# A change to a kernel

A Trainium2 kernel in raw Bass. Each change is traced through the code before it is run; then its result is given, and at the end why.

## The inputs

From the reference program:

~~~python
kernel_name = 'mk_xattn_seq_d4_seqx_r8_bd66a8'
~~~

The reference program's inputs, by name, type and shape:

~~~text
x: float32 [2, 256, 256]
ctx_2048: float32 [2, 512, 256]
mask_BxS2_ik0: int32 [2, 512]
mask_BxS2_bf1: bool [2, 512]
L0_xattn_q_w: float32 [256, 256]
L0_xattn_q_b: float32 [256]
L0_xattn_kv_w: float32 [256, 512]
L0_xattn_kv_b: float32 [512]
L0_xattn_out_w: float32 [256, 256]
L0_xattn_out_b: float32 [256]
L0_xattn_postnorm_w: float32 [256]
L0_xattn_mlp_w1: float32 [256, 1024]
L0_xattn_mlp_b1: float32 [1024]
L0_xattn_mlp_w2: float32 [1024, 256]
L0_xattn_mlp_b2: float32 [256]
L1_xattn_ln1_scale: float32 [256]
L1_xattn_ln1_offset: float32 [256]
L1_xattn_wq1: float32 [256, 2048]
L1_xattn_bq1: float32 [2048]
L1_xattn_wk1: float32 [256, 2048]
L1_xattn_bk1: float32 [2048]
L1_xattn_wv1: float32 [256, 2048]
L1_xattn_bv1: float32 [2048]
L1_xattn_wo1: float32 [2048, 256]
L1_xattn_bo1: float32 [256]
L1_xattn_bias_k1: float32 [1, 1, 16, 128]
L1_xattn_bias_v1: float32 [1, 1, 16, 128]
L1_xattn_ln2_scale: float32 [256]
L1_xattn_ln2_offset: float32 [256]
L1_xattn_wq2: float32 [256, 2048]
L1_xattn_bq2: float32 [2048]
L1_xattn_wk2: float32 [256, 2048]
L1_xattn_bk2: float32 [2048]
L1_xattn_wv2: float32 [256, 2048]
L1_xattn_bv2: float32 [2048]
L1_xattn_wo2: float32 [2048, 256]
L1_xattn_bo2: float32 [256]
L1_xattn_bias_k2: float32 [1, 1, 16, 128]
L1_xattn_bias_v2: float32 [1, 1, 16, 128]
L1_xattn_ln_mlp_scale: float32 [256]
L1_xattn_ln_mlp_offset: float32 [256]
L1_xattn_w_fc1: float32 [256, 1024]
L1_xattn_b_fc1: float32 [1024]
L1_xattn_w_fc2: float32 [1024, 256]
L1_xattn_b_fc2: float32 [256]
L2_xattn_Wq: float32 [256, 256]
L2_xattn_Wk: float32 [256, 256]
L2_xattn_Wv: float32 [256, 256]
L2_xattn_Wo: float32 [256, 256]
L2_xattn_ln_gamma: float32 [256]
L2_xattn_ln_beta: float32 [256]
L2_xattn_gate: float32 [1]
L3_xattn_ln1_w: float32 [256]
L3_xattn_ln1_b: float32 [256]
L3_xattn_q_w: float32 [256, 256]
L3_xattn_q_b: float32 [256]
L3_xattn_k_w: float32 [256, 256]
L3_xattn_k_b: float32 [256]
L3_xattn_v_w: float32 [256, 256]
L3_xattn_v_b: float32 [256]
L3_xattn_cproj_w: float32 [256, 256]
L3_xattn_cproj_b: float32 [256]
L3_xattn_ln2_w: float32 [256]
L3_xattn_ln2_b: float32 [256]
L3_xattn_fc_w: float32 [256, 1024]
L3_xattn_fc_b: float32 [1024]
L3_xattn_proj_w: float32 [1024, 256]
L3_xattn_proj_b: float32 [256]
~~~

## The kernel

This version passes the check below. Parts that the changes do not touch are left out, as marked.

~~~python
from contextlib import ExitStack
import numpy as np
import concourse.bass as bass
from concourse import mybir
F32 = mybir.dt.float32
F32R = mybir.dt.float32r
I32 = mybir.dt.int32
U8 = mybir.dt.uint8
ALU = mybir.AluOpType
ACT = mybir.ActivationFunctionType
AX = mybir.AxisListType
P = 128
B = 2
Q = 256
S = 512
D = 256
KT = D // P
ROWS = B * Q
RT = ROWS // P
# ... lines 20 to 30 left out
class Ring:
    def __init__(self, banks, sem, name):
        self.banks = banks
        self.n = len(banks)
        self.full = sem(f"{name}_full")
        self.hi_done = sem(f"{name}_hi_done")
        self.free = [sem(f"{name}_free{i}") for i in range(self.n)]
    def bank(self, job):
        return self.banks[job % self.n]
    def wait_bank(self, pe, job):
        if job >= self.n:
            pe.wait_ge(self.free[job % self.n], job // self.n)
    def wait_evacuated(self, engine, job):
        engine.wait_ge(self.free[job % self.n], job // self.n + 1)
    def freed_by(self, job):
        return self.free[job % self.n]
# ... lines 47 to 60 left out
def row_statistics(nc, link, rows, tiles, stats, moments, shifted, eps, centred):
    for t in range(tiles):
        last = nc.vector.bn_stats(stats[:, t, :], rows[:, t, :])
# ... lines 64 to 66 left out
        last = nc.vector.bn_aggr(moments[:, t, :], stats[:, t, :])
        if t == tiles - 1:
            link(last)
    if not centred:
        link(nc.vector.tensor_tensor(shifted[:, 0:tiles], moments[:, 0:tiles, 0], moments[:, 0:tiles, 0], ALU.mult))
# ... lines 72 to 74 left out
class Phase:
# ... lines 76 to 85 left out
    def sb(self, name, shape, dt=F32):
        return self.ctx.enter_context(self.nc.sbuf_tensor(f"{self.name}_{name}", shape, dt))
    def hilo(self, name, shape):
        return self.sb(name + "_hi", shape, F32R), self.sb(name + "_lo", shape, F32R)
    def psum(self, n, name="bank"):
        return [self.ctx.enter_context(self.nc.psum_tensor(f"{self.name}_{name}{i}", [P, 512], F32)) for i in range(n)]
    def sem(self, name):
        self.sems.append(self.nc.alloc_semaphore(f"{self.name}_{name}"))
        return self.sems[-1]
    def ring(self, banks):
        return Ring(banks, self.sem, "ring")
    def block(self):
        return self.ctx.enter_context(self.nc.Block())
def transpose_context(nc, io, keep):
    with Phase(nc, "prep") as ph:
        ctx_rows = ph.sb("ctx_rows", [P, CT, D])
        ring = ph.ring(ph.psum(4))
        loaded, cleared, ident_ready = ph.sem("loaded"), ph.sem("cleared"), ph.sem("ident_ready")
# ... lines 104 to 127 left out
        def _(act):
            for job, (to, _, kt, t0) in enumerate(jobs):
                act.wait_ge(ring.full, job + 1)
                nc.scalar.copy(to[0][:, kt, t0 * P:t0 * P + 512], ring.bank(job)[:, :]).then_inc(ring.hi_done, 1)
        @block.vector
        def _(dve):
            for job, (to, _, kt, t0) in enumerate(jobs):
                dve.wait_ge(ring.hi_done, job + 1)
                nc.vector.tensor_tensor(to[1][:, kt, t0 * P:t0 * P + 512], ring.bank(job)[:, :],
                                        raw(to[0][:, kt, t0 * P:t0 * P + 512]), ALU.subtract).then_inc(ring.freed_by(job), 1)
def narrow_attention(nc, io, keep, cfg):
    name, nk, queries, sources = cfg["name"], cfg["nk"], cfg["queries"], cfg["keys"]
    nkt = nk // P
    extra = nk - S
    quads = H // 4
    units = B * quads
    HEADS = units * 4
    OCTETS = B * KT
    STACKS = 3
    LAG = 8
    MAX_ROW = 49
    with Phase(nc, name) as ph:
        w_qkv = ph.sb("w_qkv", [P, 2, 3, 512], F32R)
        w_out = ph.sb("w_out", [P, 2, 2, 512], F32R)
        bias = ph.sb("bias", [P, 8])
        out_bias = ph.sb("out_bias", [P, D])
        gate = ph.sb("gate", [P, 1])
        q_parts = ph.sb("q_parts", [P, 2, KT, ROWS], F32R)
        qT = [q_parts[:, part, :, :] for part in range(2)]
        k_parts = ph.sb("k_parts", [P, 2 * KT * B * nk], F32R)
        kT = [k_parts[:, :].rearrange("p (s k n) -> p s k n", s=2, k=KT)[:, part, :, :] for part in range(2)]
        v = ph.sb("v", [P, B * nkt, H * 32])
        k_stack = [ph.sb("k_stack", [P, 4, nk], F32R),
                   w_qkv[:, :, :, :].rearrange("p s i n -> p (s i n)")[:, 0:4 * nk].rearrange("p (t n) -> p t n", t=4),
                   k_parts[:, 0:4 * nk].rearrange("p (t n) -> p t n", t=4)]
        q_stack = [ph.sb(f"q_stack{i}", [P, 8, Q], F32R)[:, :, :] for i in range(2)]
        q_stack.append(k_parts[:, 4 * nk:4 * nk + 8 * Q].rearrange("p (e n) -> p e n", e=8))
        WSLOTS = 6
        weights = ph.sb("weights", [P, WSLOTS, nkt * Q])
        flat = weights[:, :, :].rearrange("p s n -> p (s n)")
        stage = flat[:, 0:5 * 512].rearrange("p (i n) -> p i n", i=5)
        mask_raw = flat[0:1, 5 * 512:5 * 512 + B * S].bitcast(cfg["mask_dtype"])[:, 0:B * S]
        if cfg["bias_values"]:
            wide_wo = [ph.sb("wide_wo", [P, H, D])[:, :, :],
                       flat[:, 5 * 512 + B * S:5 * 512 + B * S + H * D].rearrange("p (h n) -> p h n", h=H)]
            wide_cols = ph.sb("wide_cols", [P, 2, 4, H])
            spread = ph.sb("spread", [P, 2, H, H])
            wide_loaded, spread_clear, spread_ready = ph.sem("wide_loaded"), ph.sem("spread_clear"), ph.sem("spread_ready")
        GROUPS = HEADS // 4
# ... lines 177 to 183 stand in the diff
        ring = ph.ring(ph.psum(2))
        pass1 = Ring(ph.psum(3, "max"), ph.sem, "pass1")
        pass2 = Ring(ph.psum(3, "exp"), ph.sem, "pass2")
        q_dram = nc.dram_tensor(f"{name}_q_dram", [2, D, ROWS], F32).ap()
        k_dram = nc.dram_tensor(f"{name}_k_dram", [2, D, B * nk], F32).ap()
        mask_dram = nc.dram_tensor(f"{name}_mask_dram", [1, B, nk], F32).ap()
        constants_dram = nc.dram_tensor(f"{name}_constants_dram", [1, 2, Q], F32).ap()
        max_dram = nc.dram_tensor(f"{name}_max_dram", [GROUPS, 8, P], F32).ap()
        written = [ph.sem(f"written{i}") for i in range(KT)]
        loaded, small_loaded = [ph.sem(f"loaded{i}") for i in range(5)], ph.sem("small_loaded")
        q_scaled, w_hi, w_lo = ph.sem("q_scaled"), ph.sem("w_hi"), ph.sem("w_lo")
        padded, cleared = ph.sem("padded"), [ph.sem(f"cleared{i}") for i in range(STACKS)]
        mask_ready, gate_ready, bias_ready, dve_done = ph.sem("mask_ready"), ph.sem("gate_ready"), ph.sem("bias_ready"), ph.sem("dve_done")
        selector_ready = ph.sem("selector_ready")
# ... lines 198 to 204 stand in the diff
        wo = [w_out[:, part, :, :].rearrange("p s (g n) -> p (s g) n", g=2) for part in range(2)]
        q_jobs = [(mt,) for mt in range(KT)]
        k_jobs = [(mt, b, c0, n) for mt in range(KT) for b in range(B) for c0, n in ([(0, S)] + ([(S, extra)] if extra else []))]
        v_jobs = [(b, 2 * i) for b in range(B) for i in range(nkt // 2)]
        k0 = len(q_jobs)
        v0 = k0 + len(k_jobs)
        m0 = v0 + len(v_jobs)
        u0 = m0 + (1 if cfg["bias_values"] else 0)
        def key_source(part, kt, b, c0, n):
            src, per = (sources[0], S) if c0 < S else (sources[1], extra)
            at = b * per + (c0 if c0 < S else c0 - S)
            return src[part][:, kt, at:at + n]
# ... lines 217 to 224 stand in the diff
        o0 = u0 + len(order)
        pieces1 = 2 + (1 if extra else 0)
        pieces2 = nkt // 2
        def wait_jobs(engine, some_ring, end):
            for job in range(end - some_ring.n, end):
                some_ring.wait_evacuated(engine, job)
        @block.sync
        def _(sp):
            for i in range(5):
                sp.dma_start(stage[:, i, :], io[cfg["w"]][:, i, :]).then_inc(loaded[i], 16)
                if i == 0:
                    sp.dma_start(bias[:, :], io[cfg["bias"]]).then_inc(small_loaded, 16)
                    sp.dma_start(mask_raw[:, :], io[cfg["mask"]]).then_inc(small_loaded, 16)
                    sp.dma_start(gate[:, :], io[cfg["gate"]].partition_broadcast(P)).then_inc(small_loaded, 16)
                    sp.dma_start(out_bias[:, :], io[cfg["out_bias"]].partition_broadcast(P)).then_inc(small_loaded, 16)
            if cfg["bias_values"]:
                for i in range(2):
                    sp.dma_start(wide_cols[:, i, :, :], io[f"L1_cols{i + 1}"]).then_inc(wide_loaded, 16)
                    sp.dma_start(wide_wo[i], io[f"L1_wo{i + 1}"].rearrange("(h p) n -> p h n", p=P)).then_inc(wide_loaded, 16)
            for kt in range(KT):
                ring.wait_evacuated(sp, kt)
                k_last = k0 + (kt + 1) * len(k_jobs) // KT - 1
                ring.wait_evacuated(sp, k_last)
                for part in range(2):
                    rows = slice(kt * P, (kt + 1) * P)
                    sp.dma_start(q_dram[part, rows, :], raw(qT[part][:, kt, :])).then_inc(written[kt], 16)
# ... lines 251 to 256 left out
            for o in range(OCTETS):
# ... lines 258 to 263 left out
                for a in range(2):
                    for c, (kp, qp) in enumerate(((0, 0), (0, 1), (1, 0))):
                        row = 64 * a + 16 * c
                        for to, of, at, n in ((k_stack[r][row:row + 16, :, :], k_dram[kp], b * nk, nk),
                                              (q_stack[r][row:row + 16, a:8:2, :], q_dram[qp], b * Q, Q)):
                            heads = of[kt * P:(kt + 1) * P, at:at + n].rearrange("(t a r) n -> a r t n", a=2, r=DN)[a]
                            sp.dma_start(raw(to), heads).then_inc(stack_loaded[r], 16)
                    row = 64 * a + 48
                    sp.dma_start(raw(k_stack[r][row:row + 1, :, :]),
                                 mask_dram[0:1, b:b + 1, :].broadcast_to([1, 4, nk])).then_inc(stack_loaded[r], 16)
                    sp.dma_start(raw(q_stack[r][row:row + 2, a:8:2, :]),
                                 constants_dram[0].rearrange("c (o n) -> c o n", o=1).broadcast_to([2, 4, Q])).then_inc(stack_loaded[r], 16)
        stack_dmas = 16
        @block.gpsimd
        def _(pool):
            nc.gpsimd.memset(v[:, :, :], 0.0).then_inc(padded, 1)
            for c in range(2):
                nc.gpsimd.memset(raw(constants[:, c, :]), 1.0 - c).then_inc(padded, 1)
            if cfg["bias_values"]:
                nc.gpsimd.memset(spread[:, :, :, :], 0.0).then_inc(spread_clear, 1)
            pool.wait_ge(padded, 3)
            nc.gpsimd.memset(v[:, :, :].rearrange("p c (h i) -> p c h i", h=H)[:, :, :, DN:DN + 1], 1.0).then_inc(padded, 1)
            for r in range(STACKS):
                if r == 1:
                    pool.wait_ge(ring.full, u0)
                if r == 2:
                    pool.wait_ge(written[0], 96)
                    pool.wait_ge(written[1], 64)
                nc.gpsimd.memset(raw(q_stack[r]), 0.0).then_inc(cleared[r], 1)
                pool.wait_ge(cleared[r], 1)
# ... lines 294 to 299 stand in the diff
                pool.dma_start(max_dram[k], raw(max_rows[:, k % 2, :])).then_inc(max_written[k], 16)
                pool.wait_ge(max_written[k], 16)
                for a in range(2):
                    row = 64 * a + MAX_ROW
# ... lines 304 to 309 stand in the diff
                pe.wait_ge(w_lo, 1)
                ring.wait_bank(pe, job)
                for kt in range(KT):
                    last = product3(nc, ring.bank(job)[:, :], [t[:, kt, mt * P:(mt + 1) * P] for t in wq],
                                    [t[:, kt, :] for t in queries], kt == 0, kt == KT - 1)
                last.then_inc(ring.full, 1)
            for i, (mt, b, c0, n) in enumerate(k_jobs):
                job = k0 + i
                pe.wait_ge(w_lo, 2)
                ring.wait_bank(pe, job)
                for kt in range(KT):
                    last = product3(nc, ring.bank(job)[:, 0:n], [t[:, kt, mt * P:(mt + 1) * P] for t in wk],
                                    [key_source(part, kt, b, c0, n) for part in range(2)], kt == 0, kt == KT - 1)
                last.then_inc(ring.full, 1)
            for i, (b, t0) in enumerate(v_jobs):
                job = v0 + i
                pe.wait_ge(w_lo, 3)
                ring.wait_bank(pe, job)
                for t in range(2):
                    for kt in range(KT):
                        last = product3(nc, ring.bank(job)[:, t * D:(t + 1) * D],
                                        [key_source(part, kt, b, (t0 + t) * P, P) for part in range(2)],
                                        [t_[:, kt, :] for t_ in wv], kt == 0, kt == KT - 1)
                last.then_inc(ring.full, 1)
            if cfg["bias_values"]:
                pe.wait_ge(spread_ready, 1)
# ... lines 336 to 342 left out
                octet, e = divmod(g, 8)
                r = octet % STACKS
                if e == 0:
                    pe.wait_ge(stack_loaded[r], 16 * stack_dmas * (octet // STACKS + 1))
                for qt in range(2):
                    pass1.wait_bank(pe, pieces1 * g + qt)
                    nc.tensor.matmul(pass1.bank(pieces1 * g + qt)[:, :], q_stack[r][:, e, qt * P:(qt + 1) * P],
                                     k_stack[r][:, e // 2, 0:S], start=True, stop=True).then_inc(pass1.full, 1)
                if extra:
                    job = pieces1 * g + 2
                    pass1.wait_bank(pe, job)
                    for qt in range(2):
                        last = nc.tensor.matmul(pass1.bank(job)[:, qt * extra:(qt + 1) * extra], q_stack[r][:, e, qt * P:(qt + 1) * P],
                                                k_stack[r][:, e // 2, S:nk], start=True, stop=True)
                    last.then_inc(pass1.full, 1)
            def shifted_scores(t):
                octet, e = divmod(t, 8)
                r = octet % STACKS
                if e % 4 == 0:
                    pe.wait_ge(max_loaded[t // 4], 32)
                for c in range(pieces2):
                    job = pieces2 * t + c
                    pass2.wait_bank(pe, job)
                    for half in range(2):
                        kt = 2 * c + half
                        last = nc.tensor.matmul(pass2.bank(job)[:, half * Q:(half + 1) * Q],
# ... lines 369 to 378 stand in the diff
                    else:
                        wait_jobs(pe, pass1, pieces1 * 4 * (n + 1))
                    last = nc.tensor.transpose(ring.bank(job)[0:8, 0:P], neg_max[:, n % 2, :], keep["ident"][:, :])
# ... lines 382 to 388 stand in the diff
                                                    weights[:, (4 * n + j) % WSLOTS, kt * Q:(kt + 1) * Q],
                                                    start=kt == 0, stop=kt == nkt - 1)
                else:
# ... lines 392 to 410 stand in the diff
            for t in range(RT):
                job = o0 + t
                ring.wait_bank(pe, job)
                for quad in range(quads):
                    last = product3(nc, ring.bank(job)[:, 0:D], [x[:, quad, t * P:(t + 1) * P] for x in attended],
                                    [x[:, quad, :] for x in wo], quad == 0, quad == quads - 1)
                last.then_inc(ring.full, 1)
        def unit_part(n, part):
            b, quad = divmod(n, quads)
            return attended[part][:, quad, b * Q:(b + 1) * Q]
        @block.scalar
        def _(act):
            act.wait_ge(q_scaled, 1)
            for i in range(5):
                act.wait_ge(loaded[i], 16)
                nc.scalar.copy(w[0][i], stage[:, i, :]).then_inc(w_hi, 1)
            act.wait_ge(small_loaded, 64)
            if cfg["gated"]:
                nc.scalar.activation(gate[:, :], gate[:, :], ACT.Tanh).then_inc(gate_ready, 1)
            act.wait_ge(bias_ready, 1)
            for job in range(len(q_jobs)):
                act.wait_ge(ring.full, job + 1)
                nc.scalar.activation(qT[0][:, job, :], ring.bank(job)[:, :], ACT.Identity,
                                     bias=bias[:, job:job + 1]).then_inc(ring.hi_done, 1)
            for i, (mt, b, c0, n) in enumerate(k_jobs):
                job = k0 + i
                act.wait_ge(ring.full, job + 1)
                nc.scalar.activation(kT[0][:, mt, b * nk + c0:b * nk + c0 + n], ring.bank(job)[:, 0:n], ACT.Identity,
                                     bias=bias[:, 2 + mt:3 + mt]).then_inc(ring.hi_done, 1)
            act.wait_ge(padded, 4)
            for i, (b, t0) in enumerate(v_jobs):
                job = v0 + i
                act.wait_ge(ring.full, job + 1)
                for t in range(2):
                    last = nc.scalar.copy(v[:, b * nkt + t0 + t, :].rearrange("p (h d) -> p h d", h=H)[:, :, 0:DN],
                                          ring.bank(job)[:, t * D:(t + 1) * D].rearrange("p (h d) -> p h d", h=H))
                last.then_inc(ring.freed_by(job), 1)
            if cfg["bias_values"]:
                act.wait_ge(ring.full, m0 + 1)
                nc.scalar.copy(keep["bias_values"][:, :, :].rearrange("h i n -> h (i n)"),
                               ring.bank(m0)[0:H, 0:2 * D]).then_inc(ring.freed_by(m0), 1)
            def products_out(n):
                job = job_of["v", n]
                act.wait_ge(ring.full, job + 1)
# ... lines 455 to 460 stand in the diff
                                     bias=bias[:, 4 + n % quads:5 + n % quads]).then_inc(high_ready, 1)
            act.wait_ge(written[0], 96)
            for t in range(HEADS):
                for c in range(pieces2):
                    job = pieces2 * t + c
# ... lines 466 to 476 stand in the diff
            link = Chain(dve, dve_done)
            dve.wait_ge(loaded[0], 16)
            nc.vector.tensor_scalar(stage[:, 0, :], stage[:, 0, :], cfg["scale"], None, ALU.mult).then_inc(q_scaled, 1)
            for i in range(5):
                dve.wait_ge(w_hi, i + 1)
                nc.vector.tensor_tensor(w[1][i], stage[:, i, :], raw(w[0][i]), ALU.subtract).then_inc(w_lo, 1)
            dve.wait_ge(small_loaded, 64)
            nc.vector.tensor_scalar(bias[:, 0:2], bias[:, 0:2], cfg["scale"], None, ALU.mult).then_inc(bias_ready, 1)
            if extra:
                link(nc.vector.memset(raw(mask_row[:, :, S:nk]), 0.0))
            nc.vector.tensor_scalar(mask_row[0:1, :, 0:S], mask_raw[0:1, :].rearrange("o (b s) -> o b s", b=B), 0.0, MASKED,
                                    ALU.is_equal, ALU.mult).then_inc(mask_ready, 1)
            dve.wait_ge(bias_ready, 1)
            def low(job, nth, out, col, n):
                dve.wait_ge(ring.hi_done, nth + 1)
                nc.vector.scalar_tensor_tensor(out[1], ring.bank(job)[:, 0:n], bias[:, col:col + 1], raw(out[0]),
                                               ALU.add, ALU.subtract).then_inc(ring.freed_by(job), 1)
            for job in range(len(q_jobs)):
                low(job, job, [t[:, job, :] for t in qT], job, 512)
            for i, (mt, b, c0, n) in enumerate(k_jobs):
                low(k0 + i, k0 + i, [t[:, mt, b * nk + c0:b * nk + c0 + n] for t in kT], 2 + mt, n)
            nc.vector.tensor_copy(selector[:, :].rearrange("p (j i) -> p j i", i=32),
                                  keep["ident"][:, :].rearrange("p (j i) -> p j i", i=32)[:, :, DN:DN + 1].broadcast_to([P, 4, 32])
                                  ).then_inc(selector_ready, 1)
            if cfg["bias_values"]:
                dve.wait_ge(wide_loaded, 64)
                dve.wait_ge(spread_clear, 1)
                for i in range(2):
                    last = nc.vector.tensor_tensor(spread[:, i, :, :].rearrange("p a b -> p (a b)")[:, 0:H * H:H + 1],
                                                   wide_cols[:, i, 3, :], wide_cols[:, i, 2, :], ALU.subtract)
                last.then_inc(spread_ready, 1)
            def maxima(g):
                group, e = divmod(g, 4)
                column = 4 * (e % 2) + 2 * (e // 2)
                for piece in range(pieces1):
                    job = pieces1 * g + piece
                    dve.wait_ge(pass1.full, job + 1)
                    if piece < 2:
                        out, of = neg_max[:, group % 2, column + piece:column + piece + 1], pass1.bank(job)[:, :]
                    else:
                        out = neg_max_extra[:, group % 2, column:column + 2]
                        of = pass1.bank(job)[:, 0:2 * extra].rearrange("p (m n) -> p m n", m=2)
                    nc.vector.tensor_reduce(out, of, AX.X, ALU.max, negate=True).then_inc(pass1.freed_by(job), 1)
                if e == 3:
                    if extra:
                        wait_jobs(dve, pass1, pieces1 * (g + 1))
                        nc.vector.tensor_tensor(neg_max[:, group % 2, :], neg_max[:, group % 2, :], neg_max_extra[:, group % 2, :],
                                                ALU.min).then_inc(maxima_ready, 1)
            def rows_out(k):
                job = job_of["max", k]
                dve.wait_ge(ring.full, job + 1)
# ... lines 528 to 541 stand in the diff
                                               raw(unit_part(n, 0)), ALU.add, ALU.subtract).then_inc(low_ready, 1)
            dve.wait_ge(written[0], 96)
            dve.wait_ge(written[1], 64)
            for g in range(STEPS):
                t = g - LAG
                if g < HEADS:
                    maxima(g)
# ... lines 549 to 560 stand in the diff
            for t in range(RT):
                last = nc.vector.tensor_tensor(keep["x"][:, t, :] if cfg["in_place"] else keep["sum"][:, t, :],
                                               keep["x"][:, t, :], out_bias[:, :], ALU.add)
            link(last)
            for t in range(RT):
                job = o0 + t
                rows = (keep["x"] if cfg["in_place"] else keep["sum"])[:, t, :]
                dve.wait_ge(ring.full, job + 1)
                nc.vector.scalar_tensor_tensor(rows, ring.bank(job)[:, 0:D], gate[:, 0:1] if cfg["gated"] else 1.0, rows,
                                               ALU.mult, ALU.add).then_inc(ring.freed_by(job), 1)
def normalised_rows(nc, io, keep, name, lnp, out, eps, context=False):
    with Phase(nc, name) as ph:
        parts = NormParts(ph, lnp, CT if context else RT)
        rows = ph.sb("ctx_rows", [P, CT, D]) if context else keep["x"]
        rows_loaded = ph.sem("rows_loaded")
        ring = ph.ring(ph.psum(4))
        block = ph.block()
        @block.sync
        def _(sp):
            parts.load(sp, io)
            if context:
                sp.dma_start(rows[:, :, :], io["ctx_2048"].rearrange("b (t p) d -> p (b t) d", p=P)).then_inc(rows_loaded, 16)
        @block.gpsimd
        def _(pool):
            parts.root(nc, pool)
        @block.tensor
# ... lines 587 to 598 left out
class NormParts:
    def __init__(self, ph, lnp, tiles=RT, first=0):
# ... lines 601 to 606 left out
        self.cols_loaded, self.power_set = ph.sem("cols_loaded"), ph.sem("power_set")
        self.shifted_ready, self.rstd_ready, self.normed_ready = ph.sem("shifted_ready"), ph.sem("rstd_ready"), ph.sem("normed_ready")
        self.dve_done = ph.sem("norm_step")
# ... lines 610 to 612 left out
    def root(self, nc, pool):
# ... lines 614 to 616 left out
        nc.gpsimd.tensor_tensor(self.rstd[:, :], self.shifted[:, :], self.power[:, :], ALU.pow).then_inc(self.rstd_ready, 1)
    def normalise(self, nc, dve, link, rows, eps, centred):
# ... lines 619 to 621 left out
        for t in range(self.tiles):
            mean = self.moments[:, t, 0:1] if centred else 0.0
            last = nc.vector.tensor_scalar(self.normed[:, t, :], rows[:, t, :], mean, self.rstd[:, t:t + 1],
                                           ALU.subtract, ALU.mult)
# ... lines 626 to 628 left out
        for job, (kt, t0) in enumerate(self.jobs, self.first):
# ... lines 630 to 636 left out
        for job, (kt, t0) in enumerate(self.jobs, self.first):
# ... lines 638 to 641 left out
    def split(self, nc, dve, link, ring, out):
        for job, (kt, t0) in enumerate(self.jobs, self.first):
# ... lines 644 to 646 left out
            nc.vector.tensor_tensor(lo, whole, raw(hi), ALU.subtract).then_inc(ring.freed_by(job), 1)
def mlp(nc, io, keep, cfg):
    with Phase(nc, cfg["name"]) as ph:
# ... lines 650 to 658 left out
        ring = ph.ring(ph.psum(4))
        loaded = [ph.sem(f"loaded{i}") for i in range(4)]
        small_loaded, w_hi, w_lo = ph.sem("small_loaded"), ph.sem("w_hi"), ph.sem("w_lo")
# ... lines 662 to 712 left out
        def _(act):
            for i in range(8):
                act.wait_ge(loaded[i // 2], 16)
                nc.scalar.copy(w[0][:, i, :], stage[:, i, :]).then_inc(w_hi, 1)
# ... lines 717 to 726 left out
        def _(dve):
# ... lines 728 to 738 left out
            for m in range(FT):
# ... lines 740 to 742 left out
                nc.vector.tensor_tensor(hidden[1][:, m, :], activated[:, m % 2, :], raw(hidden[0][:, m, :]),
                                        ALU.subtract).then_inc(ring.freed_by(job), 1)
            if fold:
                fold.reduce(nc, dve, keep)
            for t in range(RT):
                job = down0 + t
                dve.wait_ge(ring.full, job + 1)
                nc.vector.tensor_tensor(keep["x"][:, t, :], ring.bank(job)[:, 0:D], keep["x"][:, t, :],
                                        ALU.add).then_inc(ring.freed_by(job), 1)
class BiasKeyFold:
    def __init__(self, ph):
        self.wq = [ph.sb(f"fold_wq{i}", [P, KT, H * DW]) for i in range(2)]
        self.bias_k = [ph.sb(f"fold_bias_k{i}", [P, H * DW]) for i in range(2)]
        self.loaded = [ph.sem(f"fold_loaded{i}") for i in range(2)]
        self.multiplied = ph.sem("fold_multiplied")
# ... lines 758 to 761 left out
    def multiply(self, nc, pool):
        for i in range(2):
            pool.wait_ge(self.loaded[i], 32)
            for kt in range(KT):
                nc.gpsimd.tensor_tensor(self.wq[i][:, kt, :], self.wq[i][:, kt, :], self.bias_k[i][:, :],
                                        ALU.mult).then_inc(self.multiplied, 1)
# ... lines 768 to 773 left out
def wide_attention(nc, io, keep, cfg):
# ... lines 775 to 781 left out
    with Phase(nc, name) as ph:
# ... lines 783 to 793 left out
        attended = [ph.hilo(f"attended{j}", [P, Q]) for j in range(2)]
# ... lines 795 to 802 left out
        sums = ph.ctx.enter_context(nc.psum_tensor(f"{name}_sums", [P, RT, D], F32))
        ring = ph.ring(banks)
        loaded, small_loaded = [ph.sem(f"loaded{j}") for j in range(2)], ph.sem("small_loaded")
        pool_done, w_ready, wo_ready = ph.sem("pool_done"), ph.sem("w_ready"), ph.sem("wo_ready")
        cols_scaled, out_done, scores_full = ph.sem("cols_scaled"), ph.sem("out_done"), ph.sem("scores_full")
        max_done, exp_done, normed, dve_done = ph.sem("max_done"), ph.sem("exp_done"), ph.sem("normed"), ph.sem("dve_done")
        sums_full = ph.sem("sums_full")
        first_loaded = [ph.sem(f"first_loaded{c}") for c in range(4)]
        first_hi, first_lo, ones_set, bias_ready = ph.sem("first_hi"), ph.sem("first_lo"), ph.sem("ones_set"), ph.sem("bias_ready")
# ... lines 812 to 814 left out
        job_of, n = {}, 0
        for item in FIRST + ["norm0", "norm1", "bias_scores"] + PROJ[0:2]:
            job_of[(0, item) if item in PROJ else item] = n
            n += 1
        last_projection = lambda p: job_of[p, PROJ[-1] if p else PROJ[1]]
        for g in range(LAST + 2):
            p, u = divmod(g, UN)
            if g:
                for qt in range(2):
                    job_of["T", g - 1, qt] = n
                    n += 1
            if p + 1 < PAIRS:
                for item in SHARES[u]:
                    job_of[p + 1, item] = n
                    n += 1
            if g:
                job_of["V", g - 1] = n
                n += 1
        job_of["bias"] = n
# ... lines 834 to 853 left out
        def _(pool):
# ... lines 855 to 857 left out
            for p in range(PAIRS):
                j = p % 2
                if p:
                    pool.wait_ge(loaded[j], 16 * (p // 2 + p % 2))
                    link(nc.gpsimd.tensor_scalar(stage[j][:, 0:512], stage[j][:, 0:512], scale, 1.0, ALU.mult, ALU.mult))
                    if p >= 2:
                        pool.wait_ge(ring.full, last_projection(p - 2) + 1)
                    link(nc.gpsimd.tensor_scalar(w[j][0][:, :], stage[j][:, 0:1536], 1.0, 1.0, ALU.mult, ALU.mult))
# ... lines 866 to 872 left out
                link(nc.gpsimd.tensor_scalar(wo[j][0][:, :, :].rearrange("p h n -> p (h n)"), part, 1.0, 1.0, ALU.mult, ALU.mult))
# ... lines 874 to 876 left out
        def _(pe):
            def project(p, item):
                j, job = p % 2, job_of[p, item]
# ... lines 880 to 896 left out
            def score(g):
# ... lines 898 to 900 left out
                for qt in range(2):
                    at = b * Q + qt * P
# ... lines 903 to 905 left out
            def transposes(g):
                for qt in range(2):
                    job = job_of["T", g, qt]
# ... lines 909 to 914 left out
            def product_v(g):
                j, hh, b, h = unit(g)
                job = job_of["V", g]
                ring.wait_evacuated(pe, job_of["T", g, 0])
                ring.wait_evacuated(pe, job_of["T", g, 1])
                ring.wait_bank(pe, job)
                for kt in range(SK):
                    weights = [t[:, :].rearrange("p (q k n) -> p q k n", q=2, k=SK)[:, :, kt, :] for t in probsT[g % 2]]
                    last = product3(nc, ring.bank(job)[:, 0:Q], both(v[j], np.s_[:, b * SK + kt, hh * DW:(hh + 1) * DW]),
                                    weights, kt == 0, kt == SK - 1)
                last.then_inc(ring.full, 1)
            def output(g):
                j, hh, b, h = unit(g)
                pe.wait_ge(wo_ready, g // UN + 1)
                ring.wait_evacuated(pe, job_of["V", g])
                for qt in range(2):
                    last = product3(nc, sums[:, b * 2 + qt, :], both(attended[g % 2], np.s_[:, qt * P:(qt + 1) * P]),
# ... lines 932 to 938 left out
            job = job_of["bias_scores"]
            ring.wait_bank(pe, job)
            ring.wait_evacuated(pe, job_of["norm0"])
            ring.wait_evacuated(pe, job_of["norm1"])
# ... lines 943 to 953 left out
            for g in range(LAST + 2):
                p, u = divmod(g, UN)
                if g <= LAST:
                    if u == 0:
                        for back in range(ring.n):
                            ring.wait_evacuated(pe, job_of[p, PROJ[-1 - back]] if p else job_of[0, PROJ[1]] - back)
                        if p:
                            ring.wait_evacuated(pe, job_of[p, ("k", 1, 1)])
                            ring.wait_evacuated(pe, job_of[p, ("q", 1)])
# ... lines 963 to 975 left out
            job = job_of["bias"]
# ... lines 977 to 981 left out
            for t in range(RT):
                last = nc.tensor.matmul(sums[:, t, :], bias_probsT[:, t * P:(t + 1) * P], keep["bias_values"][:, i - 1, :],
# ... lines 984 to 997 left out
        def _(act):
            def high(job, out, column, n=512):
                act.wait_ge(ring.full, job + 1)
                source = ring.bank(job)[:, 0:n]
                if column is None:
                    nc.scalar.copy(out, source).then_inc(ring.hi_done, 1)
                else:
                    nc.scalar.activation(out, source, ACT.Identity, bias=column).then_inc(ring.hi_done, 1)
# ... lines 1006 to 1011 left out
            for item in FIRST:
                high(job_of[0, item], destination(0, item)[0], bias_of(0, item))
            parts.scale(nc, act, ring)
            job = job_of["bias_scores"]
# ... lines 1016 to 1018 left out
            for item in PROJ[0:2]:
                high(job_of[0, item], destination(0, item)[0], bias_of(0, item))
            for g in range(LAST + 2):
                p, u = divmod(g, UN)
                if g:
                    for qt in range(2):
                        high(job_of["T", g - 1, qt], probsT[(g - 1) % 2][0][:, qt * 512:(qt + 1) * 512], None)
# ... lines 1026 to 1031 left out
                if p + 1 < PAIRS:
                    for item in SHARES[u]:
                        high(job_of[p + 1, item], destination(p + 1, item)[0], bias_of(p + 1, item))
                if g:
                    j, hh, b, h = unit(g - 1)
                    high(job_of["V", g - 1], attended[(g - 1) % 2][0][:, :], cols[:, 2, h:h + 1], Q)
            job = job_of["bias"]
            act.wait_ge(ring.full, job + 1)
            nc.scalar.copy(bias_probsT[:, :], ring.bank(job)[0:H, :]).then_inc(ring.freed_by(job), 1)
        @block.vector
        def _(dve):
            link = Chain(dve, dve_done)
            highs = [0]
            def low(job, out, column, n=512):
# ... lines 1046 to 1048 left out
                if column is None:
                    nc.vector.tensor_tensor(out[1], source, raw(out[0]), ALU.subtract).then_inc(ring.freed_by(job), 1)
                else:
                    nc.vector.scalar_tensor_tensor(out[1], source, column, raw(out[0]), ALU.add,
                                                   ALU.subtract).then_inc(ring.freed_by(job), 1)
            def low_weights(n, c):
                dve.wait_ge(first_hi, n)
                part = np.s_[:, c * 512:(c + 1) * 512]
                nc.vector.scalar_tensor_tensor(w[0][1][part], stage[0][part], 1.0 if c else scale, raw(w[0][0][part]),
                                               ALU.mult, ALU.subtract).then_inc(first_lo, 1)
# ... lines 1059 to 1063 left out
            link(nc.vector.tensor_tensor(bias_product[:, :], cols[:, 0, :], cols[:, 1, :], ALU.mult))
            nc.vector.tensor_scalar(cols[:, 0, :], cols[:, 0, :], scale, None, ALU.mult).then_inc(cols_scaled, 1)
# ... lines 1066 to 1071 left out
            for item in FIRST:
                low(job_of[0, item], destination(0, item), bias_of(0, item))
            highs[0] += 2
            parts.split(nc, dve, norm_link, ring, keep["hT"])
            job = job_of["bias_scores"]
            highs[0] += 1
            dve.wait_ge(ring.hi_done, highs[0])
            last = nc.vector.tensor_scalar(keep["neg_bias_scores"][:, :, :], keep["bias_scores"][:, :, :], -1.0, None, ALU.mult)
            last.then_inc(ring.freed_by(job), 1)
            dve.wait_ge(ring.free[job % ring.n], job // ring.n + 1)
            for item in PROJ[0:2]:
                low(job_of[0, item], destination(0, item), bias_of(0, item))
            for g in range(LAST + 2):
                p, u = divmod(g, UN)
                s = g % 2
                if g <= LAST:
# ... lines 1088 to 1090 left out
                    link(nc.vector.scalar_tensor_tensor(neg_max[:, s, :], top[:, :], -1.0, keep["neg_bias_scores"][:, 2 * b:2 * b + 2, h],
                                                        ALU.mult, ALU.min))
                    nc.vector.tensor_tensor(bias_shifted[:, s, :], keep["bias_scores"][:, 2 * b:2 * b + 2, h], neg_max[:, s, :],
                                            ALU.add).then_inc(max_done, 1)
                if g:
                    for qt in range(2):
                        low(job_of["T", g - 1, qt], [t[:, qt * 512:(qt + 1) * 512] for t in probsT[(g - 1) % 2]], None)
                if g <= LAST:
                    dve.wait_ge(exp_done, 3 * (g + 1))
                    link(nc.vector.tensor_tensor(inverse[:, :], row_sum[:, s, :], bias_prob[:, s, :], ALU.add))
                    link(nc.vector.reciprocal(inverse[:, :], inverse[:, :]))
                    nc.vector.tensor_tensor(bias_probs[:, 2 * b:2 * b + 2, h], bias_prob[:, s, :], inverse[:, :], ALU.mult)
                    for qt in range(2):
                        nc.vector.tensor_scalar(probs[:, s, qt, :], probs[:, s, qt, :], inverse[:, qt:qt + 1], None,
                                                ALU.mult).then_inc(normed, 1)
                if p + 1 < PAIRS:
                    for item in SHARES[u]:
                        low(job_of[p + 1, item], destination(p + 1, item), bias_of(p + 1, item))
                if g:
                    j, hh, b, h = unit(g - 1)
                    low(job_of["V", g - 1], both(attended[(g - 1) % 2], np.s_[:, :]), cols[:, 2, h:h + 1], Q)
            dve.wait_ge(sums_full, 1)
            for t in range(RT):
                nc.vector.tensor_tensor(keep["x"][:, t, :], sums[:, t, :], keep["x"][:, t, :], ALU.add)
def program(nc, io):
    with ExitStack() as ctx:
        def sb(name, shape, dt=F32):
            return ctx.enter_context(nc.sbuf_tensor(name, shape, dt))
        keep = {"x": sb("x_rows", [P, RT, D]), "sum": sb("sum_rows", [P, RT, D]), "ident": sb("ident", [P, P]),
# ... lines 1120 to 1126 left out
        narrow_attention(nc, io, keep, dict(
            name="L0a", nk=S + Q, queries=keep["latT"], keys=[keep["ctxT"], keep["latT"]], mask="mask_ik0", mask_dtype=I32,
            w="L0_w", bias="L0_bias", out_bias="L0_bo", gate="L2_gate", gated=False, scale=1.0 / DN, in_place=False, bias_values=True))
        mlp(nc, io, keep, dict(name="L0m", rows="sum", lnp="L0_lnp", eps=1e-6, centred=False, w="L0_wm", b1="L0_b1", b2="L0_b2",
# ... lines 1131 to 1149 left out
def plain_rows(nc, keep):
    with Phase(nc, "L2q") as ph:
        ring = ph.ring(ph.psum(4))
# ... lines 1153 to 1161 left out
        def _(act):
            for kt in range(KT):
                act.wait_ge(ring.full, kt + 1)
                nc.scalar.copy(keep["hT"][0][:, kt, :], ring.bank(kt)[:, :]).then_inc(ring.hi_done, 1)
# ... lines 1166 to 1170 left out
def kernel(**inputs):
# ... lines 1172 to 1222 left out
    for name, value in t.items():
        arrays[f"in_{name}"] = np.ascontiguousarray(value)
        io[name] = nc.dram_tensor(f"in_{name}", value.shape, mybir.dt.from_np(value.dtype), kind="ExternalInput").ap()
    io["out"] = nc.dram_tensor("out_x", (B, Q, D), F32, kind="ExternalOutput").ap()
# ... lines 1227 to 1229 left out
~~~

## The check

Each version is built for the chip and then run in the instruction-level simulator with its race detector on. The run must end, and the outputs must be finite and agree with the reference within bounds. A version can fail by a data race, a semaphore race, a deadlock, NaN or inf, wrong values, a read of memory that it has not written, or a refusal by the build. The simulator fills memory that was never written with NaN and refuses most reads of bytes that still belong to an earlier tile.

## Change 1, to the kernel above

~~~diff
--- before.py
+++ after.py
@@ -177,7 +177,9 @@
         neg_max, neg_max_extra = ph.sb("neg_max", [P, 2, 8]), ph.sb("neg_max_extra", [P, 2, 8])
         max_rows = ph.sb("max_rows", [8, 2, P], F32R)
         selector = ph.sb("selector", [P, P])
-        products, quotient = ph.sb("products", [P, Q]), ph.sb("quotient", [P, Q])
+        products, sums, quotient = ph.sb("products", [P, Q]), ph.sb("sums", [P, Q]), ph.sb("quotient", [P, Q])
+        minus_one = ph.sb("minus_one", [P, 1])
+        minus_ones = minus_one[:, 0:1].broadcast_to([P, Q])
         attended = [ph.sb("attended_hi", [P, quads, ROWS], F32R), q_parts[:, :, :, :].rearrange("p s k n -> p (s k) n")]
         constants = attended[0][0:1, :, :].rearrange("o k n -> o (k n)")[:, B * nk:B * nk + 2 * Q].rearrange("o (c n) -> o c n", c=2)
         mask_row = attended[0][0:1, :, :].rearrange("o k n -> o (k n)")[:, 0:B * nk].rearrange("o (b n) -> o b n", b=B)
@@ -198,7 +200,7 @@
         stack_loaded = [ph.sem(f"stack_loaded{i}") for i in range(STACKS)]
         max_written = [ph.sem(f"max_written{k}") for k in range(GROUPS)]
         max_loaded = [ph.sem(f"max_loaded{k}") for k in range(GROUPS)]
-        maxima_ready, divided, high_ready, low_ready = ph.sem("maxima_ready"), ph.sem("divided"), ph.sem("high_ready"), ph.sem("low_ready")
+        maxima_ready, minus_one_set, inverted, divided, high_ready, low_ready = ph.sem("maxima_ready"), ph.sem("minus_one_set"), ph.sem("inverted"), ph.sem("divided"), ph.sem("high_ready"), ph.sem("low_ready")
         block = ph.block()
         w = [[w_qkv[:, part, i, :] if i < 3 else w_out[:, part, i - 3, :] for i in range(5)] for part in range(2)]
         wq, wk, wv = ([w[part][i].rearrange("p (k n) -> p k n", k=KT) for part in range(2)] for i in range(3))
@@ -217,8 +219,8 @@
         def events(g):
             t = g - LAG
             return ([("max", g // 4 - 1)] if g % 4 == 0 and 4 <= g <= HEADS else []) + \
-                   ([("v", t // 4 - 1)] if t % 4 == 1 and t >= 4 else []) + \
-                   ([("sum", t // 4 - 1)] if t % 4 == 2 and t >= 4 else [])
+                   ([("v", t // 4 - 1)] if t % 4 == 2 and t >= 4 else []) + \
+                   ([("sum", t // 4 - 1)] if t % 4 == 3 and t >= 4 else [])
         STEPS = HEADS + LAG
         order = [e for g in range(STEPS) for e in events(g)] + [("v", units - 1), ("sum", units - 1)]
         job_of = {what: u0 + i for i, what in enumerate(order)}
@@ -294,6 +296,15 @@
                 for a in range(2):
                     nc.gpsimd.memset(raw(k_stack[r][64 * a + 32:64 * a + 64, :, :]), 1.0).then_inc(cleared[r], 1)
                 pool.wait_ge(cleared[r], 3)
+            nc.gpsimd.memset(minus_one[:, :], -1.0).then_inc(minus_one_set, 1)
+            pool.wait_ge(minus_one_set, 1)
+            def divide(n):
+                ring.wait_evacuated(pool, job_of["sum", n])
+                if n:
+                    pool.wait_ge(low_ready, n)
+                nc.gpsimd.tensor_tensor(quotient[:, :], sums[:, :], minus_ones, ALU.pow).then_inc(inverted, 1)
+                pool.wait_ge(inverted, n + 1)
+                nc.gpsimd.tensor_tensor(quotient[:, :], products[:, :], quotient[:, :], ALU.mult).then_inc(divided, 1)
             for k in range(GROUPS):
                 r, half = (k // 2) % STACKS, k % 2
                 ring.wait_evacuated(pool, job_of["max", k])
@@ -304,6 +315,10 @@
                     pool.dma_start(raw(q_stack[r][row:row + 1, 4 * half + a:4 * half + 4:2, :]),
                                    max_dram[k:k + 1, 4 * a:4 * a + 4, :].rearrange("o (t m) n -> o t (m n)", m=2)
                                    ).then_inc(max_loaded[k], 16)
+                if k >= 4:
+                    divide(k - 4)
+            for n in range(GROUPS - 4, units):
+                divide(n)
         @block.tensor
         def _(pe):
             for job, (mt,) in enumerate(q_jobs):
@@ -369,10 +384,11 @@
                                                 k_stack[r][:, e // 2, kt * P:(kt + 1) * P], q_stack[r][:, e, :],
                                                 start=True, stop=True)
                     last.then_inc(pass2.full, 1)
-            def ring_job(what):
+            def ring_job(what, half=0):
                 kind, n = what
                 job = job_of[what]
-                ring.wait_bank(pe, job)
+                if not half:
+                    ring.wait_bank(pe, job)
                 if kind == "max":
                     if extra:
                         pe.wait_ge(maxima_ready, n + 1)
@@ -382,7 +398,7 @@
                 elif kind == "v":
                     b, quad = divmod(n, quads)
                     wait_jobs(pe, pass2, pieces2 * 4 * (n + 1))
-                    for kt in range(nkt):
+                    for kt in range(half * nkt // 2, (half + 1) * nkt // 2):
                         for j in range(4):
                             h = 4 * quad + j
                             last = nc.tensor.matmul(ring.bank(job)[32 * j:32 * j + 32, 0:Q], v[:, b * nkt + kt, 32 * h:32 * h + 32],
@@ -392,19 +408,26 @@
                     ring.wait_evacuated(pe, job_of["v", n])
                     pe.wait_ge(selector_ready, 1)
                     last = nc.tensor.matmul(ring.bank(job)[:, 0:Q], selector[:, :], products[:, :], start=True, stop=True)
-                last.then_inc(ring.full, 1)
+                if kind != "v" or half:
+                    last.then_inc(ring.full, 1)
             for g in range(STEPS):
                 if g < HEADS:
                     maximum_scores(g)
                 for what in events(g):
                     if what[0] == "max":
                         ring_job(what)
+                    if what[0] == "v":
+                        ring_job(what, 1)
                 if g >= LAG:
                     shifted_scores(g - LAG)
+                t = g - LAG
+                if t % 4 == 1 and t >= 4:
+                    ring_job(("v", t // 4 - 1), 0)
                 for what in events(g):
-                    if what[0] != "max":
+                    if what[0] == "sum":
                         ring_job(what)
-            ring_job(("v", units - 1))
+            for half in range(2):
+                ring_job(("v", units - 1), half)
             ring_job(("sum", units - 1))
             pe.wait_ge(low_ready, units)
             pe.wait_ge(w_lo, 5)
@@ -455,6 +478,12 @@
                 if n:
                     act.wait_ge(divided, n)
                 nc.scalar.copy(products[:, :], ring.bank(job)[:, 0:Q]).then_inc(ring.freed_by(job), 1)
+            def sums_out(n):
+                job = job_of["sum", n]
+                act.wait_ge(ring.full, job + 1)
+                if n:
+                    act.wait_ge(inverted, n)
+                nc.scalar.copy(sums[:, :], ring.bank(job)[:, 0:Q]).then_inc(ring.freed_by(job), 1)
             def high(n):
                 act.wait_ge(divided, n + 1)
                 nc.scalar.activation(unit_part(n, 0), quotient[:, :], ACT.Identity,
@@ -466,11 +495,15 @@
                     act.wait_ge(pass2.full, job + 1)
                     nc.scalar.activation(weights[:, t % WSLOTS, c * 512:(c + 1) * 512], pass2.bank(job)[:, :],
                                          ACT.Exp).then_inc(pass2.freed_by(job), 1)
-                if t % 4 == 1 and t >= 4:
+                if t % 4 == 2 and t >= 4:
                     products_out(t // 4 - 1)
                 if t % 4 == 3 and t >= 4:
-                    high(t // 4 - 1)
+                    sums_out(t // 4 - 1)
+                if t % 4 == 1 and t >= 8:
+                    high(t // 4 - 2)
+            high(units - 2)
             products_out(units - 1)
+            sums_out(units - 1)
             high(units - 1)
         @block.vector
         def _(dve):
@@ -528,14 +561,6 @@
                 if k >= 2:
                     dve.wait_ge(max_written[k - 2], 16)
                 nc.vector.tensor_copy(max_rows[:, k % 2, :], ring.bank(job)[0:8, 0:P]).then_inc(ring.freed_by(job), 1)
-            def divide(n):
-                job = job_of["sum", n]
-                dve.wait_ge(ring.full, job + 1)
-                if n:
-                    dve.wait_ge(low_ready, n)
-                nc.vector.reciprocal(quotient[:, :], ring.bank(job)[:, 0:Q]).then_inc(ring.freed_by(job), 1)
-                ring.wait_evacuated(dve, job)
-                nc.vector.tensor_tensor(quotient[:, :], products[:, :], quotient[:, :], ALU.mult).then_inc(divided, 1)
             def low_part(n):
                 dve.wait_ge(high_ready, n + 1)
                 nc.vector.scalar_tensor_tensor(unit_part(n, 1), quotient[:, :], bias[:, 4 + n % quads:5 + n % quads],
@@ -549,12 +574,9 @@
                 for what in events(g):
                     if what[0] == "max":
                         rows_out(what[1])
-                    if what[0] == "sum":
-                        divide(what[1])
-                if t % 4 == 0 and t >= 8:
+                if t % 4 == 1 and t >= 8:
                     low_part(t // 4 - 2)
             low_part(units - 2)
-            divide(units - 1)
             low_part(units - 1)
             if cfg["gated"]:
                 dve.wait_ge(gate_ready, 1)
~~~

### Trace

1. The hunks, in order.
 - Buffers: `sums` [P, Q] F32 and `minus_one` [P, 1] are added, with the broadcast view `minus_ones`.
 - Semaphores: `minus_one_set` and `inverted` are added.
 - `events`: "v" moves from t%4==1 to t%4==2, and "sum" from t%4==2 to t%4==3. This does not renumber `job_of`.
 - Pool: a memset of `minus_one`; `divide(n)` (pow, then mult); a call `divide(k - 4)` in the GROUPS loop; a tail for the rest.
 - PE: `ring_job` gains `half`; the v product is cut in two by kt; half 0 goes after `shifted_scores` at t%4==1, half 1 before it at t%4==2.
 - ACT: `sums_out` is new; `products_out`, `sums_out` and `high` get new steps.
 - DVE: `divide` is removed; `low_part` moves to t%4==1.

2. Constants. `row = 64 * a + 16 * c` is used with 16-row pieces indexed by `r=DN`, so DN = 16 and H = 16 for D = 256. Then quads = 4, units = 8, HEADS = 32, GROUPS = 8, LAG = 8, STEPS = 40. For L0a nk = 768, nkt = 6, extra = 256, pieces2 = 3. `ring` has 2 banks.

3. The job order. "max" k falls at g = 4(k+1): 4, 8, ..., 32. "v" n falls at t = 4n+6, so g = 4n+14. "sum" n falls at g = 4n+15. The order is max0, max1, max2, v0, sum0, max3, v1, sum1, max4, v2, sum2, max5, ..., max7, v5, sum5, v6, sum6, v7, sum7. With offsets from u0: v0 = 3, sum0 = 4, max3 = 5, v1 = 6, sum1 = 7, max4 = 8.

4. Does the split v product keep its accumulation? Half 0 runs kt 0..2 and half 1 runs kt 3..5; `start=kt == 0` and `stop=kt == nkt - 1` hit only the ends. The bank is waited for in half 0 only, and `ring.full` is incremented in half 1 only. Between the halves PE runs `maximum_scores(g)`, which writes pass1 banks, and no event exists at g%4==1. The zero region of a starting matmul is its own bank and quadrants, so the open group survives. This closes.

5. Can Exp overwrite `weights` before v has read them? Exp of t = 6 writes slot 0, which is head 0 of unit 0. ACT no longer passes `products_out(0)` before that Exp. It does wait on `pass2.full` ≥ 19, incremented by `shifted_scores(6)`, which PE issues after half 1 of v0. The Trainium skill says matmuls start and complete in program order, so that increment follows the reads of slot 0. The same holds for t = 4n+6 in general, and t = 4, 5 use slots 4, 5. This closes.

6. Are the new Pool operands legal? `sums`, `products`, `quotient` and `minus_one` are all in SBUF, so Pool never touches PSUM; ACT does the evacuation in `sums_out`. `minus_one` is written, then awaited with `pool.wait_ge(minus_one_set, 1)` before any pow. `ALU.pow` on a Pool `tensor_tensor` also stands in `NormParts.root`. Whether the zero-step broadcast is refused: the pattern steps one row in dim 0 and 0 in a later dim, which an access pattern encodes. No refusal is shown. Growth is about 1 KiB per partition; the total cannot be formed because the `keep` lines are left out.

7. Are the divide buffers ordered? Pow n writes `quotient` after `low_ready` ≥ n, which follows `high_ready` and so both readers of n-1. The mult waits `inverted` ≥ n+1, so the in-place read is ordered. `sums_out(n)` waits `inverted` ≥ n before overwriting `sums`. `products_out(n)` waits `divided` ≥ n before overwriting `products`. No race appears. These waits do, however, make ACT depend on Pool's progress.

8. When does Pool reach `divide(0)`? The loop begins each k with `ring.wait_evacuated(pool, job_of["max", k])`, and the call is `if k >= 4: divide(k - 4)`. For k = 0, 1, 2, 3 no divide is made. `divide(0)` therefore comes after the wait for max4, offset 8, and after its DMAs. max4 is computed by PE at g = 20 and evacuated by DVE in `rows_out(4)`, also at g = 20.

9. Is `divided` ≥ 1 needed before PE gets to g = 20? Follow ACT at t = 10: `if t % 4 == 2 and t >= 4: products_out(t // 4 - 1)` gives `products_out(1)`. There `if n: act.wait_ge(divided, n)` waits for `divided` ≥ 1. The only increment of `divided` is now the Pool mult in `divide`, the DVE version having been removed. So ACT stops in `products_out(1)` until `divide(0)` completes.

10. Does PE need `products_out(1)` before max4? At g = 18 PE finishes v1. At g = 19 (t = 11) the event is ("sum", 1), and `ring_job` executes `ring.wait_evacuated(pe, job_of["v", 1])`. The increment for that job is on the copy in `products_out(1)`. PE is an in-order stream, so ("max", 4) at g = 20 is behind this wait. ACT stuck after t = 10 also stops the pass2 evacuations, which PE needs from t = 11 on.

11. Could Pool's wait for max4 be met by another job? Offset 8 and v1 (offset 6) use the same bank of the two. The threshold `job // self.n + 1` counts evacuations of that bank; v1's own evacuation is still missing, so the count is two short. The wait cannot be met early, whatever u0's parity.

12. Could DVE release it? `rows_out(4)` begins with `dve.wait_ge(ring.full, job + 1)` for max4, which PE has not issued. The cycle is then: PE (sum1 waits for v1's evacuation) → ACT (`products_out(1)` waits `divided` ≥ 1) → Pool (`divide(0)` is behind max4's wait) → DVE (`rows_out(4)` waits `ring.full`) → PE (max4 is behind sum1). No timing changes it.

13. Is anything earlier than this cycle wrong? `products_out(0)` has no `divided` wait, and `sums_out(0)` no `inverted` wait; sum0 at offset 4 uses the bank freed by max2; max3 at offset 5 uses the bank freed by v0. v1 at offset 6 needs sum0 freed, which `sums_out(0)` does at t = 7. max_loaded for groups 2 and 3 comes from Pool k = 2, 3, which contain no divide. So the run reaches g = 18 to 19 cleanly.

14. Weighing. The certain fault is the closed wait cycle at g = 19 of L0a, present on every schedule and reached before any output is formed. A space refusal is possible but unsupported by the printed lines. The forecast is a deadlock: `divide(0)` is placed behind max4, while PE cannot reach max4 without `divide(0)`.

Verdict before the run: it deadlocks (chance of passing: 3 in 100).

### Result

The version deadlocked.

~~~text
DeadlockException: Deadlock detected!
simulate(): machine quiescent with 36 timeline(s) still parked — deadlock:
  core 0 I-1554: parked on SemWait { wait: SyncWait { sync_type: semaphore, id: 160, ant_name: Some("L0a_divided"), wait_mode: sem_ge_imm, wait_value: Some(1), wait_reg: None }, receive_overhead_ns: 8 }
  core 0 I-1925: parked on SemWait { wait: SyncWait { sync_type: semaphore, id: 161, ant_name: Some("L0a_high_ready"), wait_mode: sem_ge_imm, wait_value: Some(1), wait_reg: None }, receive_overhead_ns: 7 }
[cut]
~~~

## Trying a fix

Step 8 found it: `divide(0)` sits behind max4. The unmet `L0a_divided` 1 fits `high(0)` at t = 9, before step 9's `products_out(1)`; `L0a_high_ready` 1 is `low_part(0)`. The message is cut. A repair must put `divide(0)` behind max3, with the tail shifted to match.

~~~diff
--- before.py
+++ after.py
@@ -316,7 +316,7 @@
                                    max_dram[k:k + 1, 4 * a:4 * a + 4, :].rearrange("o (t m) n -> o t (m n)", m=2)
                                    ).then_inc(max_loaded[k], 16)
-                if k >= 4:
-                    divide(k - 4)
-            for n in range(GROUPS - 4, units):
+                if k >= 3:
+                    divide(k - 3)
+            for n in range(GROUPS - 3, units):
                 divide(n)
         @block.tensor
~~~

`divide(n)` now follows max n+3, issued at g = 4n+16; sum n is issued at g = 4n+15 and `low_part(n-1)` stands at g = 4n+13. `high(n)` needs the quotient only at g = 4n+17, so the cycle opens. The loop makes units 0 to 4 and the tail 5 to 7, each once. The remaining risk is a fault in the first executed pow or in left-out lines, which the deadlock hid; it weighs little. Chance of passing: 88 in 100.

The patched version passed the check.

The run confirms that the cycle is open and nothing behind it fails; the patched version was not run on a chip. The patch cures the fault and keeps Pool's division, giving up one group of lag. "A repair must put `divide(0)` behind max3" is too strong: behind max2 the printed order opens the cycle too. "`divide(n)` now follows max n+3" holds for units 0 to 4; the tail follows max7. The values of g given there also do not hold for sum7, `low_part(6)`, `high(6)` and `high(7)`, which stand after the loops.

## Why change 1 failed

The printed code decides the rule: a wait cannot be met when its only increment stands, in one engine's stream, behind work that needs that wait to pass. Before the change `divide` stood in DVE's own loop at its "sum" event, ahead of every later max event. A chip would hang too: the Trainium skill's page on hangs lists an unsatisfiable set of semaphore waits as a cause.

The trace in hindsight. The forecast of a deadlock was right. Step 8 decided it.

The stopping points were misplaced, because `high(0)` at t = 9 was overlooked.
- Step 9, "ACT stops in `products_out(1)`": it stops earlier, in `high(0)`.
- Step 10, "ACT stuck after t = 10": after the Exps of t = 9. PE also never reaches sum1, since `maximum_scores(19)` blocks first, on pass1 job 57.
- Step 12, "PE (sum1 waits for v1's evacuation)" and DVE in `rows_out(4)`: PE waits for pass1 job 54 to be freed, and DVE stands in `low_part(0)`, ahead of `maxima(18)`.
- Step 13, "reaches g = 18 to 19 cleanly", and step 14, "at g = 19": this fits PE alone, which stops at g = 19; ACT stops at t = 9 and DVE at g = 17.

H = 16 in step 2 was inferred from printed lines, because its definition is among the lines left out. The failing run got past the build, which settles step 6's doubts about the broadcast and space for the builder; the patched run then passed with the pow executed.

To carry over. When work moves to another engine's in-order loop, find the earliest wait on its result in every consumer, and check that nothing ahead of the moved work in its new stream depends on that consumer getting past that wait.
